# A change to a kernel

A Trainium2 kernel in Tile. Each change is traced through the code before it is run; then its result is given, and at the end why.

## The inputs

The reference program's inputs, by name, type and shape:

~~~text
L0_attn_x: float32 [8, 1024, 256]
L0_attn_Mq: float32 [256, 512]
L0_attn_Mk: float32 [256, 512]
L0_attn_Mv: float32 [256, 256]
L0_ffn_w_gate: float32 [704, 256]
L0_ffn_w_up: float32 [704, 256]
L0_ffn_w_down: float32 [256, 704]
L1_attn_w_qkv: float32 [256, 768]
L1_attn_b_qkv: float32 [768]
L1_attn_g_q: float32 [16]
L1_attn_be_q: float32 [16]
L1_attn_g_k: float32 [16]
L1_attn_be_k: float32 [16]
L1_attn_w_proj: float32 [256, 256]
L1_attn_b_proj: float32 [256]
L1_ffn_W: float32 [256, 256]
L1_ffn_b: float32 [256]
L1_ffn_R: float32 [8, 256]
L1_ffn_A: float32 [8, 16, 256]
L1_ffn_B: float32 [8, 256, 16]
~~~

## The kernel

This version passes the check below. Parts that the changes do not touch are left out, as marked.

~~~python
from contextlib import ExitStack, contextmanager
import concourse.bass as bass
import concourse.tile as tile
from concourse import mybir
from concourse.masks import make_identity
from concourse._compat import with_exitstack
F32 = mybir.dt.float32
I32 = mybir.dt.int32
AF = mybir.ActivationFunctionType
ALU = mybir.AluOpType
AX = mybir.AxisListType
PSUM = bass.MemoryType.PSUM
P = 128
PE, DVE, ACT, POOL, DMA, FREE = range(6)
AGAIN, DONE = "again", "done"
def work(*a):
    return tuple(zip(a[::2], a[1::2]))
class Clock:
    late = (0.25, 0.05, 0.06, 0.08, 0.0)
    def __init__(self):
        self.free = [0.0] * 4
        self.tick = self.idle = 0
        self.banks, self.turn, self.taken = [], 0, []
        self.aside = False
    @property
    def now(self):
        return self.free[PE]
    def set_banks(self, n):
        self.banks, self.turn = [0.0] * n, n // 2
    def take_bank(self):
        self.turn = (self.turn + 1) % len(self.banks)
        self.taken.append(self.turn)
        return self.turn
    def next_bank(self):
        return self.banks[(self.turn + 1) % len(self.banks)]
    def read_bank(self, end):
        self.banks[self.taken.pop(0)] = end
    def run(self, ops, ready=0.0, free=None):
        free = self.free if free is None else free
        t, then = ready, 0.0
        for e, us in ops:
            if e == FREE:
                t, then = 0.0, ready
                continue
            if e != DMA:
                t = max(t, free[e])
            t += us
            if e != DMA:
                free[e] = t
            t = max(t + (self.late[e] if e < DMA else 0.0), then)
        return t
class Thread:
    def __init__(self, clock, gen, at=0.0):
        self.clock, self.gen = clock, gen
        self.over = False
        self.at = at
        self.advance()
    def advance(self):
        try:
            self.item = next(self.gen)
# ... lines 61 to 65 left out
    def ready(self):
        while not self.over:
# ... lines 68 to 75 left out
            elif self.item == DONE:
                if self.at > self.clock.now:
# ... lines 78 to 81 left out
    def engine(self):
        return self.item[1 if self.item[0][0] == FREE else 0][0]
    def pe(self):
        return sum(us for e, us in self.item if e == PE)
    def start(self):
        e, free = self.engine(), self.clock.free
        t = 0.0 if self.item[0][0] == FREE or e == DMA else self.at
        if e == PE:
            t = max(t, self.clock.next_bank())
        return max(t, free[e] if e < DMA else 0.0)
    def go(self):
        c = self.clock
        if self.engine() == PE:
            c.free[PE] = max(c.now + (0.0 if c.aside else 0.2), self.start())
            c.aside = True
        self.at = max(self.at, c.run(self.item, max(self.at, c.now)))
        self.advance()
        while c.taken:
            c.read_bank(self.at)
class Streams:
    def __init__(self, clock, gens, width):
        self.clock, self.todo, self.live, self.width = clock, list(gens), [], width
        self.at = 0.0
# ... lines 105 to 108 left out
        self.live = [t for t in self.live if not t.over]
        return not self.todo and not self.live
    def ready(self):
        while not self.over():
            while self.todo and len(self.live) < self.width:
                self.live.append(Thread(self.clock, self.todo.pop(0)))
# ... lines 115 to 118 left out
class Side:
    def __init__(self, clock, gen, total, first, last):
        self.thread = Thread(clock, gen)
        self.left = self.total = total
        self.plan(first, last)
    def plan(self, first, last, keep=False, ahead=0):
        self.first, self.last, self.keep = first, last, keep
        self.begun = self.left
        self.rank = last - ahead
        return self
    def late(self, step):
        share = (step + 1 - self.first) / max(1, self.last - self.first)
# ... lines 131 to 134 left out
def interleave(clock, main, sides, pace=0.0, least=1.5):
    sides = sorted(sides, key=lambda s: s.last)
    urgent = sorted(sides, key=lambda s: s.rank)
    step, left = -1, 0.0
    for spent, *slack, late in main:
        clock.tick += 1
        clock.aside = False
        room = 0.0
        if spent is not None:
            step += 1
            need, demand = 0.0, 0.0
            for s in sides:
                demand += s.left
                need = max(need, demand / max(1, s.last - step))
            room = max(need + pace, least) - spent + max(-0.7, min(0.0, left))
        def threads():
            for s in urgent:
                if step >= s.first and not s.thread.over:
                    for t in s.thread.ready():
                        yield s, t
        def fits(s, t, more):
            e = t.engine()
            if e < DMA and t.start() > max(clock.free[e], clock.now) + 0.05:
                return False
            if t.engine() == PE and t.pe() / 2 > room:
                return False
            free = list(clock.free)
            free[PE] = max(free[PE], clock.now)
            clock.run(t.item, t.at, free)
            now = max(free[PE], clock.now + more) + late * s.late(step)
            return all(
                free[e] <= max(clock.free[e] + 1e-9, now + d)
                for e, d in zip((DVE, ACT), slack)
            )
        for with_pe in (False, True, False):
            while True:
                more = 0.0
                if room > 0:
                    ready = sum(t.pe() for _, t in threads() if t.engine() == PE)
                    more = min(room, ready)
                found = next(
                    (
                        (s, t)
                        for s, t in threads()
                        if (t.engine() == PE) == with_pe and fits(s, t, more)
                    ),
                    None,
                )
                if found is None:
                    break
                s, t = found
                room -= t.pe()
# ... lines 187 to 195 stand in the diff
def finish_one(clock, side, *others):
    found = [(t.start(), side, t) for t in side.thread.ready()]
    found += [(t.start() + 2.0, s, t) for s in others for t in s.thread.ready()]
    clock.tick += 1
    if found:
        _, s, t = min(found, key=lambda f: f[0])
        clock.aside = True
        s.go(t)
        clock.idle = 0
    else:
# ... lines 206 to 213 stand in the diff
    tc: tile.TileContext,
    x_in: bass.AP,
    mq: bass.AP,
    mk: bass.AP,
    mv: bass.AP,
# ... lines 219 to 235 left out
):
    nc = tc.nc
    B, C, D = x_in.shape
    NT = C // P
    KD = D // P
    H0, K0 = 8, 64
    V0 = D // H0
    NPR = H0 // 2
# ... lines 244 to 249 left out
    NG, HG = 4, 4
    W = HG * HD
    E = ffn_rT.shape[1]
    ER = ffn_aT.shape[1]
    RK = ER // E
    const = ctx.enter_context(tc.tile_pool(name="const", bufs=1))
    work_pool = ctx.enter_context(tc.tile_pool(name="work", bufs=2))
    psum = ctx.enter_context(tc.tile_pool(name="psum", bufs=1, space=PSUM))
    acc_bank = psum.tile([P, 512], F32, name="acc")
    rings = {}
    clock = Clock()
    spare = {"w2": 9, "w3": 6, "w4": 6, "q": 4}
    def hold(kind, n=1):
        while spare[kind] < n:
            yield AGAIN
        spare[kind] -= n
    def drop(kind, n=1):
        spare[kind] += n
    @contextmanager
    def banks(pairs, singles):
        with tc.tile_pool(name="banks", bufs=1, space=PSUM, reuse_waits="tile") as pool:
# ... lines 271 to 278 left out
    def w_ex(name):
        return work_pool.tile([P, 2, 512], F32, tag="ex", name=name, bufs=4)
    def w2(shape, name):
        return work_pool.tile(shape, F32, tag="w2", name=name, bufs=9)
    def w3(shape, name):
        return work_pool.tile(shape, F32, tag="w3", name=name, bufs=6)
    def w4(shape, name):
        return work_pool.tile(shape, F32, tag="w4", name=name, bufs=6)
    def w8(shape, name):
        return work_pool.tile(shape, F32, tag="w8", name=name, bufs=4)
    def load_x(b):
        x = work_pool.tile([P, NT, D], F32, tag="x", name=f"x_{b}", bufs=3)
# ... lines 291 to 293 left out
            nc.sync.dma_start(out=x[:, s, :], in_=xv[:, s, :])
        return x
    xs = {0: load_x(0)}
    carry = []
    blocks = {}
# ... lines 299 to 305 stand in the diff
    order = const.tile([P, E], F32, name="order")
    for e in range(E):
        nc.vector.memset(order[:, e : e + 1], float(E - e))
    def load_kxn(src, name):
        k, n = src.shape
        t = const.tile([P, k // P, n], F32, name=name)
        nc.sync.dma_start(out=t, in_=src.rearrange("(c p) n -> p c n", p=P))
        return t
    mv_sb = load_kxn(mv, "mv_sb")
# ... lines 315 to 321 stand in the diff
        )
        for _ in range(3):
            nc.gpsimd.tensor_tensor(t, y, y, ALU.mult)
            nc.gpsimd.tensor_tensor(t, t, v, ALU.mult)
            nc.gpsimd.tensor_scalar(t, t, -0.5, 1.5, ALU.mult, ALU.add)
            nc.gpsimd.tensor_tensor(y, y, t, ALU.mult)
        return y
    def normalised(dst, x, name):
        yield work(DVE, 1.06, POOL, 1.6)
        stats = work_pool.tile([P, 2, 6], F32, tag="ln_stats", name=f"st_{name}", bufs=4)
        mv = work_pool.tile([P, 2, 2], F32, tag="ln_mv", name=f"mv_{name}", bufs=4)
        for i in range(2):
            nc.vector.bn_stats(stats[:, i, :], x[:, i, :])
# ... lines 335 to 341 stand in the diff
        yield work(ACT, 1.1)
        for i in range(2):
            nc.scalar.activation(
                dst[:, i, :], x[:, i, :], AF.Identity,
                bias=shift[:, i : i + 1], scale=rstd[:, i : i + 1],
            )
    def normalised_T(dst, x, name, row=None, held=False):
        if not held:
            yield from hold("w2")
        xn = w2([P, 2, D], f"xn_{name}")
        yield from normalised(xn, x, name)
        yield work(PE, 0.44, ACT, 0.5)
# ... lines 354 to 360 left out
        if not held:
            drop("w2")
        if row is not None:
            clock.run(work(POOL, 1.3))
            nc.gpsimd.tensor_tensor(x, x, row.unsqueeze(1).to_broadcast([P, 2, D]), ALU.add)
    def layernorm_T(x, name, res, row=None, done=None, width=2):
        xnT = w8([P, KD, C], f"xnT_{name}")
        res["xnT"], res["tiles"] = xnT, 0
        def two(t0):
            while done is not None and done.get("tiles", 0) < t0 + 2:
                yield AGAIN
            if len(x.shape) == 2:
                yield from hold("w2", 2)
                yield work(DMA, 3.5)
                part = w2([P, 2, D], f"xp_{name}_{t0}")
# ... lines 376 to 382 left out
            yield from normalised_T(
                xnT[:, :, t0 * P : (t0 + 2) * P], part, f"{name}_{t0}", row, held
            )
            if held:
                drop("w2", 2)
            yield DONE
            res["tiles"] += 2
        yield Streams(clock, [two(t0) for t0 in range(0, NT, 2)], width)
    def fp4(t, n, rows, name, exact=False):
# ... lines 392 to 396 left out
        def small(tag):
            return work_pool.tile([P, 64], F32, tag=f"q_{tag}", name=f"q_{tag}_{name}", bufs=4)
        yield from hold("q")
        yield work(DVE, n / 850)
# ... lines 401 to 403 left out
        yield work(DVE, 0.5 + n / 4000 + 0.8 * exact)
        if exact:
            r_ = work_pool.tile([P, 64], F32, tag="q_r", name=f"q_r_{name}", bufs=1)[:rows, :nb]
# ... lines 407 to 416 left out
        yield work(DVE, n / 850)
        c = w3([P, NF * P], f"q_c_{name}") if n > 512 or exact else w2([P, 512], f"q_c_{name}")
# ... lines 419 to 425 left out
        yield work(DVE, n / 850)
# ... lines 427 to 431 left out
        drop("q")
    def before_attention0(b, res):
        v = w8([P, NT, D], f"v0_{b}")
        res["v"] = v
        def rest():
            while res.get("tiles", 0) < 2:
                yield AGAIN
            xnT = res["xnT"]
            if b == 0:
                yield from first_block()
            for t2 in range(0, NT, 2):
                while res["tiles"] < t2 + 2:
                    yield AGAIN
                yield work(PE, 1.71, ACT, 0.5)
                pv = psum_m()
                for i in range(2):
                    t = t2 + i
                    for c in range(KD):
                        nc.tensor.matmul(
                            pv[:, i * D : (i + 1) * D],
                            xnT[:, c, t * P : (t + 1) * P],
                            mv_sb[:, c, :],
                            start=(c == 0),
                            stop=(c == KD - 1),
                        )
                nc.scalar.copy(v[:, t2 : t2 + 2, :].rearrange("p t d -> p (t d)"), pv)
            while b == 1 and blocks[0] < NT - 1:
                yield AGAIN
            if b > 0:
                yield from first_block()
        def first_block():
            yield from hold("w2", 3)
            for i in (1, 0):
                yield work(FREE, 0, PE, 1.71, ACT, 0.5)
                project0(b, res, 0, i)
            res["block"] = True
        norm = layernorm_T(xs.get(b, x_in[b]), f"a0_{b}", res, width={0: 4, 1: 1}.get(b, 2))
        yield Streams(clock, [norm, rest()], 2)
    def project0(b, res, blk, which):
        xnT = res["xnT"]
# ... lines 472 to 474 left out
        for pr in range(NPR):
            for c in range(KD):
                nc.tensor.matmul(
                    ppv[:, pr, :],
                    w[:, c, pr * P : (pr + 1) * P],
                    xnT[:, c, blk * P : (blk + 1) * P],
# ... lines 481 to 483 left out
        dst = w2([P, NPR, P], f"qk0_{b}_{blk}_{which}")
        res[blk, which] = dst
        if which == 0:
            nc.scalar.activation(dst, ppv, AF.Copy, scale=1.0 / float(K0) ** 0.5)
        else:
            nc.scalar.copy(dst, ppv)
            other = w2([P, NPR, P], f"qk0_{b}_{blk}_2")
            res[blk, 2] = other
            for hi in range(2):
# ... lines 493 to 499 stand in the diff
        exs, zs, vzs = {}, {}, {}
        acc = {}
        pairs, done_at = [0.0, 0.0], {}
        def scores(n):
            blk, j = divmod(n, H0)
            q = res[blk, 0]
            s = rings["u"][n % 2]
            for hi in range(2):
                r = slice(hi * K0, (hi + 1) * K0)
                k = res[blk, 1 if j % 2 == hi else 2]
# ... lines 510 to 516 left out
            clock.free[PE] = max(clock.now, pairs[n % 2])
            t = clock.run(work(PE, 0.96, DVE, 1.14, ACT, 1.2), clock.now)
            pairs[n % 2] = done_at[n, "ex"] = t
            nm = work_pool.tile([P, 1], F32, tag="nm0", name=f"nm0_{b}_{n}", bufs=4)
            nc.vector.tensor_reduce(nm, s, AX.XY, ALU.max, negate=True)
            ex = w_ex(f"ex0_{b}_{n}")
            z = work_pool.tile([P, 1], F32, tag="z0", name=f"z0_{b}_{n}", bufs=4)
            nc.scalar.activation(ex, s, AF.Exp, bias=nm, accum_out=z)
            exs[n], zs[n] = ex, z
        def weights(n):
            j = n % H0
            done_at[n, "vz"] = clock.run(work(DVE, 0.1, ACT, 0.4), done_at[n, "ex"])
            rz = work_pool.tile([P, 1], F32, tag="rz0", name=f"rz0_{b}_{n}", bufs=4)
            nc.vector.reciprocal(rz, zs.pop(n))
            vz = work_pool.tile([P, H0, V0], F32, tag="vz", name=f"vz_{b}_{n}", bufs=4)
            nc.scalar.activation(vz, v[:, :, j * V0 : (j + 1) * V0], AF.Copy, scale=rz)
            vzs[n] = vz
        def values(n):
            blk, j = divmod(n, H0)
            p, t = divmod(blk, 2)
            clock.run(work(PE, 0.5), done_at[n, "vz"])
            if n % (2 * H0) == 0:
                acc[p] = acc_bank.rearrange("p (t h n) -> p t h n", t=2, h=2)
            po, ex, vz = acc[p], exs.pop(n), vzs.pop(n)
# ... lines 541 to 549 left out
        def finish(p):
            oT = work_pool.tile([P, 512], F32, tag="oT", name=f"oT0_{b}_{p}", bufs=1)
            nc.scalar.copy(oT, acc[p].rearrange("p t h n -> p (t h n)"))
            there = clock.run(work(ACT, 0.5), clock.now + 0.25)
            def rest():
                pt = psum_m()
                clock.read_bank(clock.run(work(PE, 0.6, DVE, 0.6), there))
                for i in range(4):
                    nc.tensor.transpose(
                        pt[:, i * P : (i + 1) * P], oT[:, i * P : (i + 1) * P], ident
                    )
                two = x[:, 2 * p : 2 * p + 2, :].rearrange("p t d -> p (t d)")
                nc.vector.tensor_tensor(two, two, pt, ALU.add)
                ready[b] = 2 * p + 2
            return rest
        def before(n):
            values(n - 2)
# ... lines 567 to 572 stand in the diff
            blocks[b] = blk
            if n == N - H0:
                drop("w2", 3)
            spent = 0.0
            if n >= 2:
# ... lines 578 to 583 stand in the diff
            if j in (0, 2) and blk + 1 < NT:
                project0(b, res, blk + 1, j // 2)
                clock.read_bank(clock.run(work(PE, 1.9, ACT, 0.5), clock.next_bank()))
                spent += 1.7
            if halves:
                yield spent, *ROOM[0]
                spent = 0.0
            else:
                yield None, *ROOM[0]
            if carry:
                carry.pop(0)()
                spent += 0.5
            if rest is not None:
                rest()
                rest = None
                spent += 0.5
            if n >= 2:
                rest = before(n)
# ... lines 602 to 608 stand in the diff
    wuT = const.tile([P, KD, FF], F32, name="wuT")
    wdT = const.tile([P, NF, D], F32, name="wdT")
    def prepare_fp4_weights():
        def rows_of(src, dst, nm, i0, i1):
            n = i1 - i0
            r0, rows = FCH[i0]
            yield from hold("w4")
            yield from hold("w3")
            yield work(DMA, 3.0)
            wq = w4([P, 2 * D], f"{nm}_{i0}")
            nc.sync.dma_start(
                out=wq[:rows, : n * D].rearrange("p (i d) -> p i d", d=D),
                in_=src[r0 : r0 + n * rows, :].rearrange("(i p) d -> p i d", p=rows),
            )
            yield from fp4(wq, n * D, rows, f"{nm}_{i0}", exact=True)
            yield work(PE, 0.44, ACT, 0.5)
            pt = psum_m().rearrange("p (c n) -> p c n", c=KD)
            for i in range(n):
                for c in range(KD):
                    nc.tensor.transpose(
                        pt[:, c, i * P : i * P + rows],
                        wq[:rows, i * D + c * P : i * D + (c + 1) * P],
                        ident[:rows, :rows],
                    )
            nc.scalar.copy(dst[:, :, r0 : r0 + n * rows], pt[:, :, : n * rows])
            drop("w4")
            drop("w3")
        def down_rows(i):
            yield from hold("w4")
            yield from hold("w3")
            yield work(DMA, 3.0)
            wq = w4([P, NF * P], f"wd_{i}")
            nc.sync.dma_start(out=wq[:, :FF], in_=w_down[i * P : (i + 1) * P, :])
            nc.gpsimd.memset(wq[:, FF:], 0.0)
            yield from fp4(wq, FF, P, f"wd_{i}", exact=True)
            yield from transpose_ff(wdT[:, :, i * P : (i + 1) * P], wq)
            drop("w4")
            drop("w3")
        weights_done["fp4"] = False
        parts = [
            rows_of(src, dst, nm, *i)
            for i in ((0, 2), (2, 4), (4, 5), (5, 6))
            for src, dst, nm in ((w_gate, wgT, "wg"), (w_up, wuT, "wu"))
        ]
        yield Streams(clock, [*parts, down_rows(0), down_rows(1)], 4)
        yield DONE
        weights_done["fp4"] = True
    weights_done = {}
    def transpose_ff(dst, src):
        for f0, f1 in ((0, 4), (4, 6)):
            go = work(PE, 0.11 * (f1 - f0), ACT, 0.1 * (f1 - f0) + 0.1)
            yield go if f0 == 0 else work(FREE, 0) + go
# ... lines 661 to 668 left out
    def feedforward0(b, done):
        x = xs[b]
        res = {}
        begun = {"tiles": 0}
        ahead = 3
        done["tiles"] = 0
        def quantised(t2):
            while begun["tiles"] < t2 - ahead or ready.get(b, 0) < t2 + 2:
                yield AGAIN
            nm = f"{b}_{t2}"
            yield from hold("w2", 2)
            xq = w2([P, 2, D], f"xq_{nm}")
# ... lines 681 to 683 left out
            yield work(PE, 0.44, ACT, 0.5)
# ... lines 685 to 689 left out
            drop("w2")
            xqT = w2([P, 2, KD, P], f"xqT_{nm}")
            nc.scalar.copy(xqT.rearrange("p i c t -> p (i c t)"), pt)
            yield DONE
            res[t2] = xqT
# ... lines 695 to 705 left out
        def one(t):
            t2, i = t // 2 * 2, t % 2
            while t2 not in res or begun["tiles"] < t or not weights_done.get("fp4"):
                yield AGAIN
            nm = f"{b}_{t}"
            xqT = res[t2]
            yield from hold("w3", 2)
            for f in range(2):
                yield work(FREE, 0, PE, 1.17, ACT, 0.36, DVE, 0.44)
                if f == 0:
                    begun["tiles"] += 1
                    clock.run(work(POOL, 0.15))
# ... lines 718 to 723 left out
            for f in range(2):
                yield work(FREE, 0, PE, 1.17, DVE, 0.44)
# ... lines 726 to 728 left out
            if i == 1:
                drop("w2")
# ... lines 731 to 733 left out
            yield work(PE, 2.56, DVE, 0.35)
# ... lines 735 to 740 left out
            drop("w3", 2)
            yield DONE
            done["tiles"] += 1
        tiles = beside([one(t) for t in range(NT)], 3 if b == 0 else 4)
        pairs = beside([quantised(t2) for t2 in range(0, NT, 2)], 2)
        yield Streams(clock, [tiles, pairs], 2)
    wqkv_sb = const.tile([P, KD, 3 * D], F32, name="wqkv_sb")
    wproj_sb = const.tile([P, KD, D], F32, name="wproj_sb")
    bqk_sb = const.tile([P, 2, D], F32, name="bqk_sb")
    bproj_sb = const.tile([P, D], F32, name="bproj_sb")
    bffn_sb = const.tile([P, D], F32, name="bffn_sb")
    bv_sb = const.tile([P, KD], F32, name="bv_sb")
    gb_sb = const.tile([P, 2, 2, HD], F32, name="gb_sb")
    wT_sb = const.tile([P, KD, D], F32, name="wT_sb")
    arT_sb = const.tile([P, KD, ER + E], F32, name="arT_sb")
    bT_sb = const.tile([ER, D], F32, name="bT_sb")
# ... lines 757 to 765 left out
        for i, (g, be) in enumerate(((g_q, be_q), (g_k, be_k))):
# ... lines 767 to 772 left out
    def center(t, n, name):
        rows = t.rearrange("p (h d) -> p h d", d=HD)
        mean = work_pool.tile([P, 64], F32, tag="q_sc", name=f"mean_{name}", bufs=4)
# ... lines 776 to 780 left out
    def prepare_layer1():
        yield work(DMA, 4.0)
        load_layer1_weights()
        yield work(DVE, 0.1)
        nc.vector.tensor_scalar(
            gb_sb[:, :, 0, :], gb_sb[:, :, 0, :], float(HD) ** -0.5, None, ALU.mult
        )
        for c in range(KD):
            yield work(DVE, 1.4)
            center(wqkv_sb[:, c, : 2 * D], 2 * H1, f"w{c}")
        yield work(DVE, 1.4)
        center(bqk_sb.rearrange("p s n -> p (s n)"), 2 * H1, "b")
        yield from hold("w4", 2)
        yield work(DVE, 0.5, PE, 0.9, DVE, 0.35)
        pb = psum_m()
        for c in range(KD):
            rows = w4([P, P], f"bv_{c}")
            nc.vector.tensor_scalar(
                rows, ident, 0.0, bv_sb[:, c : c + 1], ALU.mult, ALU.add
            )
            nc.tensor.matmul(
                pb[:, :D], rows, wproj_sb[:, c, :], start=(c == 0), stop=(c == KD - 1)
            )
        nc.vector.tensor_tensor(bproj_sb, bproj_sb, pb[:, :D], ALU.add)
        drop("w4", 2)
    q_aug = [const.tile([P, NT, HG, 32], F32, name=f"q_aug{i}") for i in range(2)]
    k_aug = const.tile([P, NT, HG, 32], F32, name="k_aug")
    v_aug = [const.tile([P, NT, HG, 20], F32, name=f"v_aug{i}") for i in range(3)]
    def init_pads():
        for t in q_aug:
            nc.gpsimd.memset(t, 0.0)
        for t in (k_aug, *v_aug):
            nc.gpsimd.memset(t, 0.0)
# ... lines 814 to 820 stand in the diff
        for i in range(4):
            nc.tensor.transpose(
                pt[:, i * P : (i + 1) * P],
                src[:, t4 + i].rearrange("p h d -> p (h d)"),
# ... lines 825 to 836 stand in the diff
        cols = slice(g * W, (g + 1) * W)
        parts = 2 if G == 0 else 1
        yield from hold("w4", 2 * parts)
        qk = w4([P, NT, 2, W], f"qk1_{nm}")
        nc.gpsimd.memset(qa[:, :, :, HD : HD + 1], 0.0)
        TP = NT // parts
        for p in range(parts):
            ts = slice(p * TP, (p + 1) * TP)
            for t2 in range(p * TP, (p + 1) * TP, 2):
                while res["tiles"] < t2 + 2:
                    yield AGAIN
                yield work(FREE, 0, PE, 1.28, DVE, 0.34, ACT, 0.2)
                pq = psum_m()
                pqv = pq[:, : 6 * W].rearrange("p (t s w) -> p t s w", t=2, s=3)
                for i in range(2):
                    t = t2 + i
                    for c in range(KD):
                        nc.tensor.matmul(
                            pqv[:, i],
                            xnT[:, c, t * P : (t + 1) * P],
# ... lines 857 to 872 left out
            var = work_pool.tile([P, nr], F32, tag="var1", name=f"var1_{nm}_{p}")
# ... lines 874 to 876 left out
            yield work(DVE, 0.1 + nr / 60, POOL, 3.6)
            nc.vector.tensor_reduce(var, sq, AX.X, ALU.add)
            nc.gpsimd.tensor_scalar(var, var, 1.0 / HD, 1e-5, ALU.mult, ALU.add)
            rstd = rsqrt(var, nr, f"{nm}_{p}")
            yield work(DVE, 0.1 + nr / 60)
            nc.vector.scalar_tensor_tensor(
                rows, rows, 1.0, rstd.unsqueeze(2).to_broadcast([P, nr, HD]), ALU.mult, ALU.mult
# ... lines 884 to 887 left out
            for s, dst in ((1, k_aug), (0, qa)):
# ... lines 889 to 893 left out
                while s == 1 and p == 0 and aug["busy"]:
                    yield AGAIN
                aug["busy"] = True
                yield work(POOL, 2.5 / parts)
                nc.gpsimd.tensor_tensor(part, part, gain, ALU.mult)
                nc.gpsimd.tensor_tensor(dst[:, ts, :, :HD], part, bias, ALU.add)
            for dst, dT in ((k_aug, kT), (qa, qT)):
                for t4 in range(p * TP, (p + 1) * TP, 4):
                    go = work(PE, 0.44, ACT, 0.5)
                    first = dst is k_aug and t4 == p * TP
                    yield go if first else work(FREE, 0) + go
                    heads_T(dT, dst, t4)
                if dst is k_aug and p == parts - 1:
                    aug["busy"] = False
        drop("w4", 2 * parts - 2)
        yield DONE
        group[G] = (kT, qT)
    def maxima(G):
        kT, qT = group[G]
        qa = q_aug[G % 2]
        mx = work_pool.tile([P, 2, NT, HG], F32, tag="mx1", name=f"mx1_{G}")
        def put(t0):
            nc.vector.scalar_tensor_tensor(
                qa[:, t0 : t0 + 4, :, HD : HD + 1].rearrange("p t h o -> p t (h o)"),
                mx[:, 0, t0 : t0 + 4],
                1.0,
                mx[:, 1, t0 : t0 + 4],
                ALU.mult,
                ALU.min,
            )
        for s in range(32):
            t, half, hp = s // 4, s // 2 % 2, s % 2
            pms = []
            for i in range(2):
                h = 2 * hp + i
                r = slice(h * 32, (h + 1) * 32)
                pm = psum_m()
                nc.tensor.matmul(
                    pm,
                    qT[r, t * P : (t + 1) * P],
                    kT[r, half * 512 : (half + 1) * 512],
                    start=True,
                    stop=True,
                )
                pms.append((h, pm))
            for h, pm in pms:
                nc.vector.tensor_reduce(
                    mx[:, half, t, h : h + 1], pm, AX.X, ALU.max, negate=True
                )
# ... lines 943 to 958 stand in the diff
            m = next(nxt, 0) is None
            scores(G, s)
            n = len(clock.taken)
            clock.free[PE] = max(clock.now, *(clock.banks[k] for k in clock.taken))
            t = clock.run(work(PE, 1.07), clock.now) - 0.2
            for k in range(n):
                end = clock.run(work(ACT, 0.5) if k >= n - 2 else work(DVE, 0.6), t)
                clock.read_bank(end)
            there[s] = end
        def other(pe, *ops):
            clock.read_bank(clock.run(work(PE, pe + 0.2, *ops), clock.next_bank()))
            return pe
        def scores(G, s):
            kT, qT = group[G]
# ... lines 973 to 987 left out
        def values(G, half, t, exs, first=0, end=512):
            va = v_aug[G % 3]
            clock.run(work(PE, 0.13 + (end - first) / 600), there[half * 16 + 2 * t + 1])
            for h in range(HG):
                nc.tensor.matmul(
                    acc_bank[h * 32 : h * 32 + 20, first:end],
                    va[:, t, h, :],
                    exs[h][:, first:end],
                    start=(t == 0 and first == 0),
# ... lines 997 to 1001 left out
            group_done["values"] += half
            oT = work_pool.tile([P, 512], F32, tag="oT", name=f"oT1_{G}_{half}", bufs=1)
            nc.vector.tensor_copy(oT, acc_bank)
            clock.run(work(DVE, 0.6), clock.now)
            return G, half, oT
        def give(G, half, oT):
# ... lines 1008 to 1014 left out
            rs = work_pool.tile([P, 4, HG, 1], F32, tag="rs1", name=f"rs1_{G}_{half}")
# ... lines 1016 to 1018 left out
                    "p t (h d) -> p t h d", h=HG
                ),
                ptv[:, :, :, :HD],
                rs.to_broadcast([P, 4, HG, HD]),
                ALU.mult,
            )
# ... lines 1025 to 1031 stand in the diff
            while more and G + 1 not in group:
                finish_one(clock, *sides)
            nxt = maxima(G + 1) if more else iter(())
            for i in range(16):
                spent = 0.0
                half_step(G, 2 * i)
                if carry:
                    carry.pop(0)()
                    spent += 0.7
                if out_of is not None:
                    give(*out_of)
                    spent += other(0.5, DVE, 0.6)
                    out_of = None
# ... lines 1045 to 1052 stand in the diff
                part = 256 if idle and behind is not None else 0
                if part:
                    values(*behind, 0, part)
                half_step(G, 2 * i + 1)
                yield None, *ROOM[3]
                if behind is not None:
                    out_of = values(*behind, part)
# ... lines 1060 to 1066 stand in the diff
                give(*out_of)
                other(0.5, DVE, 0.6)
            carry.insert(0, rest)
        carry.append(last)
    projected_tiles = [{"tiles": 0} for _ in range(B)]
    def project1(b, o):
        x = xs[b]
        done = projected_tiles[b]
        def projected(t2):
            while heads_done.get(b, 0) < t2 + 2:
                yield AGAIN
            yield from hold("w2")
            yield work(PE, 0.44, ACT, 0.5)
            pt = psum_m()
            for i in range(2):
                for c in range(KD):
                    nc.tensor.transpose(
                        pt[:, (i * KD + c) * P : (i * KD + c + 1) * P],
                        o[:, t2 + i, c * P : (c + 1) * P],
                        ident,
                    )
            oT = w2([P, 2, KD, P], f"oTTs_{b}_{t2}")
            nc.scalar.copy(oT.rearrange("p t c n -> p (t c n)"), pt)
            yield work(PE, 1.71, DVE, 0.6)
            po = psum_m()
            for i in range(2):
                for c in range(KD):
                    nc.tensor.matmul(
                        po[:, i * D : (i + 1) * D],
                        oT[:, i, c, :],
                        wproj_sb[:, c, :],
                        start=(c == 0),
                        stop=(c == KD - 1),
                    )
            two = x[:, t2 : t2 + 2, :].rearrange("p t d -> p (t d)")
            nc.vector.tensor_tensor(two, two, po, ALU.add)
            drop("w2")
            yield DONE
            done["tiles"] += 2
        yield Streams(clock, [projected(t2) for t2 in range(0, NT, 2)], 2)
    def feedforward1(b):
        yield Streams(clock, [four_tiles(b, t4) for t4 in range(0, NT, 4)], 1)
    def four_tiles(b, t4):
# ... lines 1110 to 1112 left out
        while projected_tiles[b]["tiles"] < t4 + 2:
            yield AGAIN
        yield from hold("w2", 5)
        gh = w2([P, T4, E, RK], f"gh_{nm}")
        G = work_pool.tile([P, T4, E], F32, tag="gate", name=f"gate_{nm}")
        xnTs = {}
        def two(i2):
            t2 = t4 + i2
            while projected_tiles[b]["tiles"] < t2 + 2:
                yield AGAIN
            xnT = w2([P, KD, 2 * P], f"f1T_{b}_{t2}")
            xnTs[i2] = xnT
            yield from normalised_T(xnT, x[:, t2 : t2 + 2, :], f"f1_{b}_{t2}", bffn_sb, True)
            yield work(PE, 0.91, ACT, 0.45)
            pav = psum_m()[:, : 2 * (ER + E)].rearrange("p (t n) -> p t n", t=2)
            for i in range(2):
                for c in range(KD):
                    nc.tensor.matmul(
                        pav[:, i, :],
                        xnT[:, c, i * P : (i + 1) * P],
# ... lines 1133 to 1141 left out
        def col(tag):
            return work_pool.tile([P, T4], F32, tag=f"g_{tag}", name=f"g_{tag}_{nm}")
        def table(tag):
            return work_pool.tile([P, T4, E], F32, tag=f"g_{tag}", name=f"g_{tag}_{nm}")
# ... lines 1146 to 1149 left out
        yield work(DVE, 0.4, ACT, 0.2)
# ... lines 1151 to 1153 left out
        yield work(DVE, 0.6)
# ... lines 1155 to 1164 left out
        yield work(DVE, 1.1)
        first_largest(k1, G)
        yield work(DVE, 1.2)
        nc.vector.scalar_tensor_tensor(rest, k1, -2.0, G, ALU.mult, ALU.add)
        first_largest(k2, rest)
        yield work(DVE, 1.2)
# ... lines 1171 to 1176 left out
        yield work(DVE, 0.6)
# ... lines 1178 to 1184 left out
        yield work(PE, 0.44, ACT, 0.5)
        ghT = w2([P, T4, P], f"ghT_{nm}")
# ... lines 1187 to 1193 left out
        for i2 in (0, 2):
            t2 = t4 + i2
            xnT = xnTs[i2]
            yield work(PE, 2.56, DVE, 0.6)
            po = psum_m()
            for i in range(2):
                dst = po[:, i * D : (i + 1) * D]
                for c in range(KD):
                    nc.tensor.matmul(
                        dst,
                        xnT[:, c, i * P : (i + 1) * P],
# ... lines 1205 to 1212 left out
        drop("w2", 5)
    def chain(*gens):
        for g in gens:
            yield Streams(clock, [g], 1)
    def beside(gens, width):
# ... lines 1218 to 1224 stand in the diff
    def main_of(b):
        n, x, done = nrm[b], xs[b], {}
        f = feedforward0(b, done)
# ... lines 1228 to 1236 stand in the diff
            p.plan(first, last, keep, ahead=20 * (i > 0))
# ... lines 1238 to 1272 stand in the diff
        if 0 < b < B - 1:
            if b + 1 not in xs:
# ... lines 1275 to 1303 stand in the diff
            sides.append(end)
        with banks(0, 7):
            interleave(clock, attention1(b, os_[b], sides), sides)
            if last:
                while carry:
                    carry.pop(0)()
                finish(clock, end)
# ... lines 1311 to 1314 left out
):
# ... lines 1316 to 1332 left out
    for name, a in ins.items():
        a = np.ascontiguousarray(a)
        arrays[f"in_{name}_dram"] = a
        args.append(
            nc.dram_tensor(
# ... lines 1338 to 1341 left out
    args.append(nc.dram_tensor("out_0_dram", shape, F32, kind="ExternalOutput").ap())
# ... lines 1343 to 1347 left out
~~~

## The check

Each version is built for the chip and then run in the instruction-level simulator with its race detector on. The run must end, and the outputs must be finite and agree with the reference within bounds. A version can fail by a data race, a semaphore race, a deadlock, NaN or inf, wrong values, a read of memory that it has not written, or a refusal by the build. The simulator fills memory that was never written with NaN and refuses most reads of bytes that still belong to an earlier tile. Tile gives a tile its slot at its first write; tiles of one tag take their slots in the order in which the code first writes them, while other ready work may be reordered; a deadlock over slots is found when the kernel is built.

## Change 1, to the kernel above

~~~diff
--- before.py
+++ after.py
@@ -187,9 +187,10 @@
                 s.go(t)
         if spent is not None:
             left = room
+    kept = [s for s in sides if s.keep]
     for s in sides:
         if not s.keep:
-            finish(clock, s)
+            finish(clock, s, *kept)
 def finish(clock, side, *others):
     while not side.thread.over:
         finish_one(clock, side, *others)
@@ -206,8 +207,8 @@
         clock.free[PE] += 0.2
         clock.idle += 1
         assert clock.idle < 4000
-ROOM = ((4, 5, 1), (3, 4, 1), (1, 1, 1), (2, 2, 1))
-COSTS = (1.8, 66.3, 7.0, 8.6, 16.6, 12.0, 4.9, 35.0, 0.5)
+ROOM = ((4, 5, 1), (3, 4, 1), (1, 1, 1), (2, 2, 1), (2, 3, 1))
+COSTS = (1.8, 66.3, 7.0, 8.6, 16.6, 12.0, 4.9, 0.5)
 @with_exitstack
 def transformer_kernel(
     ctx: ExitStack,
@@ -299,7 +300,7 @@
     ready = {}
     ident = const.tile([P, P], F32, name="ident")
     make_identity(nc, ident)
-    neg_half = const.tile([P, 64], F32, name="neg_half")
+    neg_half = const.tile([P, 2], F32, name="neg_half")
     nc.vector.memset(neg_half, -0.5)
     floor = const.tile([P, 1], F32, name="floor")
     nc.vector.memset(floor, 1e-12)
@@ -315,7 +316,7 @@
     mq_sb = load_kxn(mq, "mq_sb")
     mk_sb = load_kxn(mk, "mk_sb")
     def rsqrt(v, n, name):
-        y = work_pool.tile([P, n], F32, tag="var1_y", name=f"y_{name}", bufs=1)
+        y = work_pool.tile([P, n], F32, tag="var1_y", name=f"y_{name}", bufs=2)
         t = work_pool.tile([P, n], F32, tag="var1_t", name=f"t_{name}", bufs=1)
         nc.gpsimd.tensor_scalar(
             y.bitcast(I32), v.bitcast(I32), -0.5, float(0x5F3759DF), ALU.mult, ALU.add
@@ -335,7 +336,7 @@
             nc.vector.bn_aggr(mv[:, i, :], stats[:, i, :])
         rstd = work_pool.tile([P, 2], F32, tag="ln_rstd", name=f"rs_{name}", bufs=4)
         nc.gpsimd.tensor_scalar(rstd, mv[:, :, 1], 1e-5, None, ALU.add)
-        nc.gpsimd.tensor_tensor(rstd, rstd, neg_half[:, :2], ALU.pow)
+        nc.gpsimd.tensor_tensor(rstd, rstd, neg_half, ALU.pow)
         shift = work_pool.tile([P, 2], F32, tag="ln_shift", name=f"sh_{name}", bufs=4)
         nc.gpsimd.tensor_tensor(shift, mv[:, :, 0], rstd, ALU.mult)
         nc.gpsimd.tensor_scalar(shift, shift, -1.0, None, ALU.mult)
@@ -493,7 +494,7 @@
                 nc.sync.dma_start(
                     out=other[hi * K0 : (hi + 1) * K0], in_=dst[(1 - hi) * K0 : (2 - hi) * K0]
                 )
-    def attention0(b, res, halves=False, begin=None):
+    def attention0(b, res, sides, halves=False, begin=None):
         x = xs[b]
         v = res["v"]
         N = NT * H0
@@ -567,6 +568,8 @@
             values(n - 1)
             return finish(n // (2 * H0) - 1) if n % (2 * H0) == 0 else None
         rest = None
+        while spare["w2"] < 3:
+            finish_one(clock, *sides)
         spare["w2"] -= 3
         for n in range(0, N, 2):
             blk, j = divmod(n, H0)
@@ -578,6 +581,8 @@
                 weights(n - 1)
             scores(n)
             scores(n + 1)
+            if n == N - 2:
+                drop("w2", 3)
             if n == 0 and begin is not None:
                 begin()
             weights(n)
@@ -602,7 +607,6 @@
             yield spent, *ROOM[1]
         def last():
             weights(N - 1)
-            drop("w2", 3)
             carry.insert(0, before(N))
         carry.append(last)
     wgT = const.tile([P, KD, FF], F32, name="wgT")
@@ -814,7 +818,7 @@
             nc.gpsimd.memset(t[:, :, :, HD : HD + 1], 1.0)
     heads_done = {}
     aug = {"busy": False}
-    group_done = {"values": 0}
+    group_done = {"values": 0, "queries": 0}
     group = {}
     def heads_T(dst, src, t4):
         pt = psum_m()
@@ -825,12 +829,10 @@
                 ident,
             )
         nc.scalar.copy(dst[:, t4 * P : (t4 + 4) * P], pt)
-    def prepare_group(b, g, res, then=None):
+    def prepare_group(b, g, res):
         G = b * NG + g
         nm = f"{b}_{g}"
-        while "xnT" not in res or group_done["values"] < G - 2:
-            yield AGAIN
-        while then is not None and then not in group:
+        while "xnT" not in res or group_done["values"] < G - 2 or group_done["queries"] < G - 1:
             yield AGAIN
         xnT = res["xnT"]
         va, qa = v_aug[G % 3], q_aug[G % 2]
@@ -943,16 +945,6 @@
             if s % 16 == 15:
                 put(s // 16 * 4)
             yield
-    def maxima_alone(G):
-        while G not in group:
-            yield AGAIN
-        nxt = maxima(G)
-        for s in range(32):
-            yield work(FREE, 0, PE, 1.07, DVE, 0.6, DVE, 0.6)
-            next(nxt)
-            if s in (18, 31):
-                yield work(PE, 0.44, ACT, 0.5)
-                heads_T(group[G][1], q_aug[G % 2], s // 19 * 4)
     def attention1(b, o, sides):
         exs, there = {}, {}
         def half_step(G, s):
@@ -1025,7 +1017,26 @@
             if g == NG - 1:
                 heads_done[b] = half * 4 + 4
         behind, out_of = None, None
-        put_off = b > 0
+        if b == 0:
+            while 0 not in group:
+                finish_one(clock, *sides)
+            first = maxima(0)
+            for i in range(16):
+                spent = 0.0
+                next(first)
+                next(first)
+                clock.free[PE] = max(clock.now, *(clock.banks[k] for k in clock.taken))
+                t = clock.run(work(PE, 1.07), clock.now) - 0.2
+                for k in range(4):
+                    clock.read_bank(clock.run(work(DVE, 0.6), t))
+                if carry:
+                    carry.pop(0)()
+                    spent += 0.7
+                if i == 10:
+                    heads_T(group[0][1], q_aug[0], 0)
+                    spent += other(0.5, ACT, 0.5)
+                yield spent, *ROOM[4]
+            next(first, None)
         for g in range(NG):
             G = b * NG + g
             more = G + 1 < B * NG
@@ -1045,8 +1056,9 @@
                 if i == 9 and more:
                     heads_T(group[G + 1][1], q_aug[(G + 1) % 2], 0)
                     spent += other(0.5, ACT, 0.5)
-                if i == 2 and put_off:
+                if i == 2:
                     heads_T(group[G][1], q_aug[G % 2], 4)
+                    group_done["queries"] = G + 1
                     spent += other(0.5, ACT, 0.5)
                 yield spent, *ROOM[2]
                 idle = more and not clock.aside and spent == 0.0
@@ -1060,7 +1072,6 @@
                 behind = (G, i // 8, i % 8, dict(exs))
             next(nxt, None)
             drop("w4", 2)
-            put_off = True
         def last():
             out_of = values(*behind)
             def rest():
@@ -1218,7 +1229,7 @@
         yield Streams(clock, gens, width)
     def side(gen, parts, first, last):
         return Side(clock, gen, sum(parts), first, last)
-    C_LN, C_FF0, C_PREP, C_PROJ, C_FFN1, C_PRE0, C_WEIGHTS, C_MAX, C_LAYER1 = COSTS
+    C_LN, C_FF0, C_PREP, C_PROJ, C_FFN1, C_PRE0, C_WEIGHTS, C_LAYER1 = COSTS
     pre = [dict() for _ in range(B)]
     nrm = [dict() for _ in range(B)]
     os_ = {}
@@ -1228,9 +1239,6 @@
         ln = layernorm_T(x, f"a1_{b}", n, bproj_sb, done)
         g = prepare_group(b, 0, n)
         parts = [side(f, [C_FF0], 0, 0), side(ln, [C_LN], 0, 0), side(g, [C_PREP], 0, 0)]
-        if b == 0:
-            parts.append(side(maxima_alone(0), [C_MAX], 0, 0))
-            parts.append(side(prepare_group(0, 1, n, then=0), [C_PREP], 0, 0))
         return parts
     def plan(parts, first, *lasts, keep=False):
         return [
@@ -1238,35 +1246,27 @@
             for i, (p, last) in enumerate(zip(parts, lasts))
         ]
     with banks(2, 3):
-        weights = side(prepare_fp4_weights(), [C_WEIGHTS], 0, 24)
+        weights = side(prepare_fp4_weights(), [C_WEIGHTS], 0, 44)
         first = side(before_attention0(0, pre[0]), [C_PRE0], 0, 0)
         while not pre[0].get("block"):
-            finish_one(clock, first, weights)
+            finish_one(clock, first)
         def begin():
-            finish(clock, first, weights)
+            finish(clock, first)
             init_pads()
             clock.run(work(POOL, 6.0))
         xs[1] = load_x(1)
         main = main_of(0)
-        interleave(
-            clock,
-            attention0(0, pre[0], halves=True, begin=begin),
-            [
-                weights,
-                side(prepare_layer1(), [C_LAYER1], 10, 40),
-                side(before_attention0(1, pre[1]), [C_PRE0], 0, 28),
-                *plan(main, 14, 74, keep=True),
-            ],
-            0.425,
-        )
+        sides = [
+            weights,
+            side(prepare_layer1(), [C_LAYER1], 30, 90),
+            side(before_attention0(1, pre[1]), [C_PRE0], 10, 56),
+            *plan(main, 36, 84, keep=True),
+        ]
+        interleave(clock, attention0(0, pre[0], sides, halves=True, begin=begin), sides, 0.425)
         xs[2] = load_x(2)
         ahead = main_of(1)
-        interleave(
-            clock,
-            attention0(1, pre[1], halves=True),
-            [*plan(main, 0, 14, 20, 32, 57, 60), *plan(ahead, 40, 150, keep=True)],
-            0.425,
-        )
+        sides = [*plan(main, 0, 40, 46, 52), *plan(ahead, 40, 150, keep=True)]
+        interleave(clock, attention0(1, pre[1], sides, halves=True), sides, 0.425)
         main = ahead
     for b in range(B):
         last = b == B - 1
@@ -1275,29 +1275,28 @@
                 xs[b + 1] = load_x(b + 1)
             main = main_of(b + 1)
             with banks(2, 3):
-                interleave(
-                    clock,
-                    attention0(b + 1, pre[b + 1]),
-                    [
-                        side(project1(b - 1, os_[b - 1]), [C_PROJ], 0, 12),
-                        *plan(main, 8, 84, keep=True),
-                    ],
-                    0.85,
-                )
+                sides = [
+                    side(project1(b - 1, os_[b - 1]), [C_PROJ], 0, 12),
+                    *plan(main, 8, 84, keep=True),
+                ]
+                interleave(clock, attention0(b + 1, pre[b + 1], sides), sides, 0.85)
         os_[b] = w8([P, NT, D], f"o1_{b}")
+        o = 16 if b == 0 else 0
         sides = [
-            side(prepare_group(b, 2, nrm[b]), [C_PREP], 0, 12),
-            side(prepare_group(b, 3, nrm[b]), [C_PREP], 17, 28),
+            side(prepare_group(b, 2, nrm[b]), [C_PREP], o, o + 12),
+            side(prepare_group(b, 3, nrm[b]), [C_PREP], o + 17, o + 28),
         ]
+        if b == 0:
+            sides.append(side(prepare_group(0, 1, nrm[0]), [C_PREP], 0, 14))
         if last:
             sides.append(side(project1(b - 1, os_[b - 1]), [C_PROJ], 0, 16))
         else:
             group1 = prepare_group(b + 1, 1, nrm[b + 1])
-            sides += [*plan(main, 0, 32, 40, 46), side(group1, [C_PREP], 48, 60)]
+            sides += [*plan(main, 0, o + 32, o + 40, o + 46), side(group1, [C_PREP], o + 48, o + 60)]
         if b > 0:
             sides.append(side(feedforward1(b - 1), [C_FFN1], 0, 62))
         if b + 2 < B:
-            sides.append(side(before_attention0(b + 2, pre[b + 2]), [C_PRE0], 36, 62))
+            sides.append(side(before_attention0(b + 2, pre[b + 2]), [C_PRE0], o + 36, o + 62))
         if last:
             end = beside([project1(b, os_[b]), feedforward1(b)], 2)
             end = side(end, [C_PROJ, C_FFN1], 57, 68).plan(57, 68, keep=True)
~~~

### Trace

1. Hunks in order.
- `interleave`: sides not kept are finished with the kept sides as `*others`. Trace order only.
- `ROOM` gains entry 4; `COSTS` loses `C_MAX`.
- `neg_half` shrinks to [P, 2] and is read whole.
- `rsqrt`: tag `var1_y` goes from 1 to 2 slots.
- `attention0` takes `sides`, loops until `spare["w2"]` is 3, and moves one `drop("w2", 3)` from `last()` to `n == N - 2`.
- `group_done` gains `"queries"`; `prepare_group` loses `then` and gates on it (`q_aug`, tag `w4`).
- `maxima_alone` is removed.
- `attention1`: a prologue for b == 0 runs `maxima(0)` (four `psum_m` tiles a trip, `mx1`, `q_aug[0]`, qT); `put_off` goes; `i == 2` always transposes tiles 4 to 7.
- Plans: `main_of(0)` has three parts; new step numbers; `prepare_group(0, 1)` moves under `banks(0, 7)`.

2. Tuples and shapes. `COSTS` has 8 values and the unpacking has 8 names. `ROOM[4]` = (2, 3, 1) unpacks as two slacks and `late`. `plan(main, 0, 40, 46, 52)` gives three lasts for three parts. `rstd` is [P, 2] and `neg_half` is [P, 2], both SBUF, legal on GpSimd, written by the memset. No other printed line reads `neg_half`.

3. SBUF growth. `nr` comes from `qk` of [P, NT, 2, W] in rows of HD: 8 × 2 × 4 = 64 rows at most, with NT = 8 from the 32 trips of `maxima`. One more `var1_y` slot is 256 bytes per partition; `neg_half` gives back 248 before padding. The total cannot be formed, and the growth is small.

4. Prologue by hand. `maxima(0)` has 32 yields; 16 trips × 2 `next` consume all, and `next(first, None)` ends it. Trip i runs s = 2i, 2i+1. With `s % 16 == 15`, `put(0)` is issued at s = 15 (i = 7) and `put(4)` at s = 31 (i = 15). `put(0)` reads `mx[:, 0:2, 0:4]`, written by s = 0..15 for t = 0..3, both halves, all four heads. `heads_T(..., 0)` at i = 10 follows `put(0)`. Tiles 4 to 7 are transposed at i == 2 of g = 0, after `put(4)`.

5. Does the maximum read a qT already shifted? After i = 10, s ≥ 22 gives t ≥ 5, columns 640 upward; the rewrite covers columns 0..511. Columns 512..1023 keep the first transpose, made after `memset(qa[..., HD:HD+1], 0.0)`, until the prologue is over. The maxima are therefore unshifted.

6. Does `scores` read query columns 512..1023 before the late transpose? Lines 973 to 987 are left out. The printed `behind = (G, i // 8, ...)` and `heads_done[b] = half * 4 + 4` tie half to query tiles and put half 1 at i ≥ 8. The transpose at i = 2 is six trips earlier, so G = 0 has the shifted rows in time.

7. PSUM in the prologue. `banks(0, 7)` gives 7 singles beside `acc_bank`: 8 banks. Each `psum_m` tile is written by one matmul with `start=True, stop=True` and reduced on VectorE within the same s. The two matmuls of one s use rows `h * 32`, different row tiles, each with its own `pm`. The Trainium skill (PSUM — Partial Sum Buffer) states that different row tiles may not write one bank at once; separate live tiles avoid it. The clock takes four banks and reads four; `heads_T` takes one and `other` reads it. At i = 0 the carry is `last()` of `attention0`: `weights` and no PSUM tile. At i = 1 `before(N)` uses `acc_bank`; at i = 2 `rest` takes one `psum_m` and reads one. `clock.taken` stays balanced.

8. Does the carry reach `acc_bank` safely? All three carry items end by i = 2 of the prologue, and the first `values` of `attention1` comes after trip 15. `rings["u"]` of the closed pool is used only by `scores` of `attention0`, not by the carry.

9. `q_aug` overwrite. `prepare_group(G)` memsets and writes `q_aug[G % 2]`. The last reader for group G − 2 is the transpose at i == 2, which sets `queries = G − 1`. The gate `queries < G - 1` holds the writer until then. For G = 2: needs 1, set at g = 0, i = 2. Without it, `prepare_group(0, 2)`, open from step 16, could overwrite `q_aug[0]` before that transpose. G = 0 and G = 1 pass at once (−1, 0). G = 3 needs 2 and `values` ≥ 1. G = 4, in `ahead`, needs 3, reached at g = 2 of `attention1(0)`.

10. Can the gate hang the trace? At the end of `attention0(1)` the sides finished are `main_of(0)`, none gated on `queries`. The kept G = 4 thread only yields `AGAIN` before any `hold`. In `attention1`, `while more and G + 1 not in group` needs `queries` ≥ G and `values` ≥ G − 1; the first was set at i == 2 of G − 1. Each gate is met before the main loop depends on it.

11. The lost `then=0`. `prepare_group(0, 0)` is finished by the end of the second `interleave`, since it is not kept there; `prepare_group(0, 1)` is created afterwards. `k_aug` is free (`aug["busy"] = False`). The order survives by construction.

12. `w2` count in `attention0`. Block 0 holds 3 in `first_block`; the loop reserves 3 more. `project0` runs at j = 0, 2 while `blk + 1 < NT`, so block 7 is projected in block 6. At n = N − H0 block 6 has been read for the last time: drop. At n = N − 2, `scores(N − 2)` and `scores(N − 1)` are the last readers of `res[7, *]`, and the drop follows them. `weights` and `values` use `ex`, `z0`, `vz`, not `w2`. Any later `w2` tile waits only on matmuls already issued. Six held, six dropped.

13. The new loop before `spare["w2"] -= 3`. For b = 0 only `first` has run: four `two` threads with at most 4 slots and the block with 3 leave at least 2 of 9, and `first` is not in `sides`. Can the loop starve? `first_block` starts at `tiles` ≥ 2, and `drop("w2")` precedes that count, so one thread has dropped: at most 3 + 3 held, 3 spare. The loop is skipped. For later b, kept `feedforward0` threads holding `w2` are in `sides` and advance to their drops.

14. Slot tags without a `hold`. `w8` has 4 slots. At `attention1(0)`: `xnT_a1_0`, `o1_0`, `v0_1` until the carry ends at i = 1, later `xnT_a1_1`, then `v0_2` and `xnT_a0_2`. `xnT_a1_0` now lives until `prepare_group(0, 3)`, planned for steps 33 to 44, and `before_attention0(2)` opens at 52. At 52 the live set can be `o1_0`, `xnT_a1_1`, `xnT_a0_2`, `v0_2`: four, provided group 3 is done. `while G + 1 not in group` at g = 2 (step 48) forces group 3 complete. That closes it.

15. `w4`. Each finished group keeps 2 of 6 until `drop("w4", 2)`. Groups 0 and 1 hold 4; group 2 takes 2 with `parts` = 1. Group 3 waits for the drop after g = 0. `hold` bounds it.

16. `finish(clock, s, *kept)`: kept threads advance only through their own gates; those that guard data (such as `ready` and `weights_done`) are set after the writes are issued, so no read moves ahead of its writer.

17. Weighing. No fault follows from the printed lines. What remains possible is a slot cycle or trace assertion from the new plan numbers, or a tight SBUF total. The riskiest new access is the write of `q_aug[0]` by group 2 against the late transpose of group 0; `group_done["queries"] < G - 1` closes it. The version should pass.

Verdict before the run: it passes the check (chance of passing: 77 in 100).

### Result

The version passed the check. It also gave the right result on a Trainium2 chip.

## Why change 1 passed

A near version deadlocked:

~~~text
DeadlockException: Deadlock detected!
Tile y_0_2_0_4614 (needed by I-4616, InstTensorScalarPtr from kernel.py::321) is waiting for a slot of tag 'var1_y' of pool 'work' (bufs=1); all of that tag's slots are held by y_0_1_0_4543.
If the tiles on a line above must be live at the same time, raise bufs= for their tag or give some of them another tag.
  line 1341, in kernel: with tile.TileContext(nc) as tc:
~~~

From that version to this one (the hunks that bear on the fault; 7 others are left out):

~~~diff
--- before.py
+++ after.py
@@ -317,5 +317,5 @@
     mk_sb = load_kxn(mk, "mk_sb")
     def rsqrt(v, n, name):
-        y = work_pool.tile([P, n], F32, tag="var1_y", name=f"y_{name}", bufs=1)
+        y = work_pool.tile([P, n], F32, tag="var1_y", name=f"y_{name}", bufs=2)
         t = work_pool.tile([P, n], F32, tag="var1_t", name=f"t_{name}", bufs=1)
         nc.gpsimd.tensor_scalar(
@@ -819,5 +819,5 @@
     heads_done = {}
     aug = {"busy": False}
-    group_done = {"values": 0}
+    group_done = {"values": 0, "queries": 0}
     group = {}
     def heads_T(dst, src, t4):
@@ -833,5 +833,5 @@
         G = b * NG + g
         nm = f"{b}_{g}"
-        while "xnT" not in res or group_done["values"] < G - 2:
+        while "xnT" not in res or group_done["values"] < G - 2 or group_done["queries"] < G - 1:
             yield AGAIN
         xnT = res["xnT"]
@@ -1059,4 +1059,5 @@
                 if i == 2:
                     heads_T(group[G][1], q_aug[G % 2], 4)
+                    group_done["queries"] = G + 1
                     spent += other(0.5, ACT, 0.5)
                 yield spent, *ROOM[2]
~~~

The weak place is tag `var1_y`. A group's `y` stays live across a yield, from `rstd = rsqrt(var, nr, ...)` to the VectorE `scalar_tensor_tensor` that reads it. The rule comes from the message: tiles of one tag that must be live together need that many slots.

In the near version the only group gate before group 2's `hold` was `group_done["values"] < G - 2`, open at once for G = 2. `finish_one(clock, *sides)` ignores planned steps, so likely `while more and G + 1 not in group` advanced group 2 beside group 1. The message shows `y_0_2_0_4614` waiting for the single slot held by `y_0_1_0_4543`; the rest of the cycle is not named.

Two lines now close it. `group_done["queries"] < G - 1` holds group 2 until `group_done["queries"] = G + 1` at `i == 2` of group 0, which follows the loop that completes group 1, so the two no longer overlap. `bufs=2` would also hold both tiles. Either line alone: not run.

The original kernel had `bufs=1` too. There group 1 was finished under `attention0` before group 2 was created, and the `values` gate likely kept later groups apart. The gate also protects `q_aug[G % 2]` against an early memset; no run shows that fault. The chip result is a separate run, also right.

The trace in hindsight. The forecast was right, but on partial grounds: step 9 found the gate only as protection for `q_aug`, and step 3 treated `var1_y` as space alone.

Step 7, "At i = 1 `before(N)` uses `acc_bank`; at i = 2 `rest`": `last()` calls `before(N)` itself at i = 0, and `rest` runs at i = 1. Step 8, "All three carry items end by i = 2": two items, ending at i = 1. Step 14, "`v0_1` until the carry ends at i = 1": its last read is at i = 0.

Step 14 also overlooked that `finish_one` ignores planned steps. Step 9's "open from step 16" likewise holds for `interleave` alone: without the gate, `finish_one` could advance group 2 sooner, beside group 1. Steps 3 and 6 rested on left-out lines. The result settles step 17's doubts on slots, assertion and space.

To carry over. When a change moves two instances of one generator into the same `sides` list, list every tag whose tile lives across a yield without a `hold`. Check that a gate keeps the instances apart or that `bufs` covers both, counting loops such as `finish_one` that ignore the planned steps.
